# A change to a kernel

A Trainium2 kernel in raw Bass. Each change is traced through the code before it is run; then its result is given, and at the end why.

## The inputs

From the reference program:

~~~python
kernel_name = 'mk_adaln_ffn_d2_seqx_r4_f4bc80'
~~~

The reference program's inputs, by name, type and shape:

~~~text
x: float32 [32, 256, 256]
cond_8: float32 [32, 8]
L0_cond_W_up: float32 [8, 512, 256]
L0_cond_b_up: float32 [8, 512]
L0_cond_W_gate: float32 [8, 512, 256]
L0_cond_b_gate: float32 [8, 512]
L0_cond_W_down: float32 [8, 256, 512]
L0_cond_b_down: float32 [8, 256]
L0_ffn_attn_norm_w: float32 [256]
L0_ffn_ffn_norm_w: float32 [256]
L0_ffn_wq: float32 [256, 256]
L0_ffn_wk: float32 [64, 256]
L0_ffn_wv: float32 [64, 256]
L0_ffn_wo: float32 [256, 256]
L0_ffn_gate_w: float32 [8, 256]
L0_ffn_expert_w: float32 [8, 256, 256]
L1_cond_W_base: float32 [256, 256]
L1_cond_b_base: float32 [256]
L1_cond_As: float32 [8, 16, 256]
L1_cond_Bs: float32 [8, 256, 16]
L1_ffn_gate_w: float32 [16, 256]
L1_ffn_Wg: float32 [16, 512, 256]
L1_ffn_Wu: float32 [16, 512, 256]
L1_ffn_Wd: float32 [16, 256, 512]
L1_ffn_Ws_g: float32 [512, 256]
L1_ffn_Ws_u: float32 [512, 256]
L1_ffn_Ws_d: float32 [256, 512]
~~~

## The kernel

This version passes the check below. Parts that the changes do not touch are left out, as marked.

~~~python
from contextlib import ExitStack
import concourse.bass as bass
from concourse import mybir
F32 = mybir.dt.float32
F32R = mybir.dt.float32r
BF16 = mybir.dt.bfloat16
U32 = mybir.dt.uint32
ALU = mybir.AluOpType
ACT = mybir.ActivationFunctionType
AX_X = mybir.AxisListType.X
P = 128
B, S, D = 32, 256, 256
TT = S // P
KT = D // P
PAIRS = B // 2
# ... lines 16 to 41 left out
NH, NKV, HD = 16, 4, 16
G = NH // NKV
VW = NKV * HD
class AttentionConstants:
# ... lines 46 to 48 left out
    def __init__(self, nc, ctx, sem):
# ... lines 50 to 67 left out
        self.gate = sb("gate", [P, KT, 2 * EM], F32R)
# ... lines 69 to 78 left out
def cond_ffn_phase(nc, sem, x_t, w_ug, w_dn, cond, c0, at, norm_w, w_qk, w_v, w_o, ident_in, mask_in, route_consts):
    UG = 2 * KT * H0
    DN = HT0 * D
    with ExitStack() as ctx:
        def sb(name, shape, dt=F32):
            return ctx.enter_context(nc.sbuf_tensor(name, shape, dt))
        cond_sb = sb("cond_sb", [B, E0])
        cond_top = sb("cond_top", [B, 8])
        cond_arg = sb("cond_arg", [B, 8], U32)
        expert_col = sb("expert_col", [B, B])
        expert_t = sb("expert_t", [B, B])
        expert_row = sb("expert_row", [1, B], U32)
# ... lines 91 to 178 left out
        def _(act):
# ... lines 180 to 213 left out
            def attention_weights():
# ... lines 215 to 219 left out
                for t in range(KT):
# ... lines 221 to 223 left out
                    nc.scalar.activation(at.gate[:, t, 0:EM], at.gate_raw[:, t], ACT.Copy, scale=at.norm2[:, t:t + 1]).then_inc(at.w_hi_done, 1)
# ... lines 225 to 255 left out
        def _(dve):
# ... lines 257 to 305 left out
            def attention_weights():
                dve.wait_ge(at.w_hi_done, at.HIGHS)
                for t in range(KT):
                    for lo, raw, norm, hi in ((at.wqk_lo[:, t, 0:G], at.wqk_raw[:, t, 0:G], at.norm_q, at.wqk_hi[:, t, 0:G]),
                                              (at.wqk_lo[:, t, G], at.wqk_raw[:, t, G], at.norm, at.wqk_hi[:, t, G]),
                                              (at.wv[:, t, VW:2 * VW], at.wv_raw[:, t], at.norm, at.wv[:, t, 0:VW]),
                                              (at.gate[:, t, EM:2 * EM], at.gate_raw[:, t], at.norm2, at.gate[:, t, 0:EM])):
# ... lines 313 to 377 left out
REGION = B * S + P
TILES0 = B * S * 2 // P + EM
SORTED = EM * REGION + EM * P
RULES = 64 + EM * EM
def attention_phase(nc, sem, c0, at, x, sums, sorted_rows, routes, later_weights, ended):
    with ExitStack() as ctx:
# ... lines 384 to 406 left out
        v = [sb(f"v{n}", [P, TT, NKV, 32]) for n in range(4)]
        neg_max = [sb(f"neg_max{q}", [P, NKV, G]) for q in range(2)]
        shift = [sb(f"shift{q}", [NH, P]) for q in range(2)]
        weights_diag1 = [sb(f"weights_diag1_{p}", [P, NKV, G * P]) for p in range(2)]
        weights_diag0 = sb("weights_diag0", [P, NKV, G * P])
        weights_full = sb("weights_full", [P, NKV, G * P])
        ot_sb = [sb(f"ot_sb{q}", [P, G, P]) for q in range(2)]
        rinv = [sb(f"rinv{q}", [P, G, NKV]) for q in range(2)]
# ... lines 415 to 422 left out
        top_at = sb("top_at", [P, 2 * TT, 8], U32)
# ... lines 424 to 485 left out
        shift_in = [sem(f"shift_in{q}") for q in range(2)]
        turned_done = [sem(f"at_turned_done{g}") for g in range(NKV)]
        exp_done = sem("exp_done")
        kept_done = sem("kept_done")
        rinv_done = sem("rinv_done")
        o_hi_done = sem("o_hi_done")
        sum_done = sem("sum_done")
        sum_out = [sem(f"sum_out{n}") for n in range(4)]
        pick_step = sem("pick_step")
        odds_done = sem("odds_done")
        row_step = sem("row_step")
        scattered = [sem(f"scattered{p}") for p in range(2)]
        zeros_set = sem("zeros_set")
        zeros_out = sem("zeros_out")
        we_hi_done = sem("we_hi_done")
# ... lines 501 to 507 stand in the diff
            return i[0], i[1] + n
        def exists(b):
            return not isinstance(b[0], int) or 0 <= 4 * b[0] + b[1] < B
        def times(a, b, c):
            return (4 * a) * b[0] + (a * b[1] + c)
        def turn(b):
            return 2 * b[0] + b[1] // 2
        def turn4(b):
            return b[0] + b[1] // 4
        def pieces_ahead(order, name, i):
            names = [n for n, _, _ in order]
            if isinstance(i[0], int):
                at_i = 4 * i[0] + i[1]
                whole = sum(0 <= n + off < end for n in range(FIRST, at_i) for _, off, end in order)
                return whole + sum(0 <= at_i + off < end for _, off, end in order[:names.index(name)])
# ... lines 523 to 525 left out
        def per_b(name, i):
            return pieces_ahead(B_ORDER, name, i)
# ... lines 528 to 541 left out
        def even(i):
            return i[1] % 2 == 0
        def pair_times(a, b, c):
            return (2 * a) * b[0] + (a * ((b[1] - b[1] % 2) // 2) + c)
        def par(b):
            return (b[1] // 2) % 2
        def weight_parts(i):
            return range(2 * (i[1] - B - 1), 2 * (i[1] - B)) if isinstance(i[0], int) and B < i[1] <= B + 4 else ()
# ... lines 550 to 554 left out
        def _(sp):
# ... lines 556 to 558 left out
            def load_to_add(b):
                if exists(later(b, -2)):
# ... lines 561 to 585 left out
            def body(i):
# ... lines 587 to 592 left out
                if exists(i):
                    move_shift(i, 0)
                if exists(later(i, -1)):
                    load_to_add(later(i, -1))
                if exists(later(i, -3)):
                    store(later(i, -3))
                if exists(later(i, 4)):
                    load_to_normalise(later(i, 4))
                if exists(later(i, 1)):
# ... lines 602 to 604 left out
            for n in range(4):
                sp.wait_ge(sum_out[n], 16 * B // 4)
        @block.gpsimd
        def _(pool):
            def roots(b):
                pool.wait_ge(msq_done, times(1, b, 1))
                until(pool, normed_done, times(2, b, 0))
                nc.gpsimd.tensor_tensor(rstd[:], msq[:], minus_half[:, 0:TT], ALU.pow).then_inc(rstd_done, 1)
            def roots2(b):
                pool.wait_ge(msq2_done, pair_times(1, b, 1))
                until(pool, pick_step, pair_times(PICKS, b, -PICKS))
                nc.gpsimd.tensor_tensor(rstd2[par(b)][:], msq2[:], minus_half[:], ALU.pow).then_inc(rstd2_done, 1)
            def keep_earlier(b, q):
                tile = weights_diag1[b[1] % 2] if q else weights_diag0
                for g in range(NKV):
                    pool.wait_ge(exp_done, times(12, b, (0 if q else 4) + g + 1))
                    alone(pool)
                    part = tile[:, g, :].rearrange("p (j s) -> p j s", j=G)
                    nc.gpsimd.affine_select(part, part, [[0, G], [1, P]], ALU.is_ge, 0.0, base=0, channel_multiplier=-1).then_inc(kept_done, 1)
            def scatter(b, t):
                if t == 0:
                    pool.wait_ge(row_step, pair_times(ROWS, b, 3))
                    alone(pool)
                for n in range(2):
                    to = bass.IndirectOffsetOnAxis(ap=row_now[par(b)][:, TT * (b[1] % 2) + t, n:n + 1], axis=0)
                    nc.gpsimd.indirect_dma_start(out=sorted_rows, out_offset=to, in_=h_sb[b[1] % 4][:, t, :], in_offset=None).then_inc(scattered[b[1] % 2], 16)
            def add_x(b):
                pool.wait_ge(a_free, per_a("out_proj", later(b, 2)) + 1)
                pool.wait_ge(x_in[b[1] % 4], 16 * turn4(b) + 16)
                nc.gpsimd.tensor_tensor(x_sb[b[1] % 4][:], x_sb[b[1] % 4][:], h_sb[b[1] % 4][:], ALU.add).then_inc(sum_done, 1)
# ... lines 635 to 651 stand in the diff
                nc.gpsimd.memset(v[n][:], 0.0).then_inc(set_done, 1)
            pool.wait_ge(set_done, 5)
            for n in range(4):
                nc.gpsimd.memset(v[n][:, :, :, HD:HD + 1], 1.0).then_inc(set_done, 1)
            pool.wait_ge(set_done, 9)
            over_batches(pool, body)
            for p in range(2):
                pool.wait_ge(scattered[p], 16 * 2 * TT * B // 2)
        @block.scalar
        def _(act):
            def square_sums(b):
                act.wait_ge(c0n_in[b[1] % 2], 16 * turn(b) + 16)
                until(act, msq_done, times(1, b, 0))
                for t in range(TT):
                    until(act, ssq_done, times(2, b, t))
                    nc.scalar.activation(squares[:], c0n[b[1] % 2][:, t, :], ACT.Square, accum_out=ssq[:, t:t + 1]).then_inc(ssq_done, 1)
            def square_sums2(i, b):
                act.wait_ge(a_free, per_a("out_proj", i) + 1)
                until(act, msq2_done, pair_times(1, b, -1))
                for t in range(TT):
                    until(act, ssq2_done, times(2, b, t))
                    column = TT * (b[1] % 2) + t
                    nc.scalar.activation(squares2[:], h_sb[b[1] % 4][:, t, :], ACT.Square, accum_out=ssq2[par(b)][:, column:column + 1]).then_inc(ssq2_done, 1)
            def normalise(b):
# ... lines 676 to 688 stand in the diff
                nc.scalar.activation(ot_sb[q][:].rearrange("p j s -> p (j s)"), piece_a[:], ACT.Copy).then_inc(a_free, 1)
            def norm_high(i):
                act.wait_ge(norm_t_done, times(1, i, 3))
                nc.scalar.activation(nt_hi[:].rearrange("p k s -> p (k s)"), piece_b[:], ACT.Copy).then_inc(nt_hi_done, 1)
            def h_high(i):
                act.wait_ge(h_t_done, times(1, i, -1))
                nc.scalar.activation(ht_hi[:].rearrange("p k s -> p (k s)"), piece_b[:], ACT.Copy).then_inc(ht_hi_done, 1)
            def out_high(i):
                act.wait_ge(out_t_done, times(1, i, 0))
                nc.scalar.activation(o_hi[:].rearrange("p k s -> p (k s)"), piece_b[:], ACT.Copy).then_inc(o_hi_done, 1)
            def keep_q(i):
                act.wait_ge(queries_done, times(2, i, 6))
                nc.scalar.activation(q_t[(i[1] + 2) % 4][:, 2:4, :], piece_a[:].rearrange("p (j s) -> p j s", j=2), ACT.Copy).then_inc(a_free, 1)
            def keep_shift(i):
                act.wait_ge(max_t_done, times(2, i, 3))
# ... lines 704 to 737 stand in the diff
                                         scale=at.norm2[:, part // 4:part // 4 + 1]).then_inc(we_hi_done, 1)
            over_batches(act, body)
        @block.vector
        def _(dve):
            def maxima(b, r, g):
                dve.wait_ge(scores_done, times(12, b, 4 * r + g + 1))
                bank_ = slot(2 * r + 1, g)[:]
                if r < 2:
                    out, src = neg_max[1][:, g, 2 * r:2 * r + 2], bank_.rearrange("p (j s) -> p j s", j=2)
                else:
                    out, src = neg_max[0][:, g, :], bank_.rearrange("p (j s) -> p j s", j=G)
                nc.vector.tensor_reduce(out, src, AX_X, ALU.max, negate=True).then_inc(max_done, 1)
            def keep_shift(i):
                dve.wait_ge(max_t_done, times(2, i, 2))
                nc.vector.tensor_copy(shift[0][:], piece_b[0:NH, 0:P]).then_inc(b_free, 1)
            def by_head():
                return piece_a[:].rearrange("p (j g c) -> p j g c", j=G, g=NKV)
            def inverse_sums(i, q):
                dve.wait_ge(heads_done, times(2, i, q - 1))
                nc.vector.reciprocal(rinv[q][:].unsqueeze(3), by_head()[:, :, :, HD:HD + 1]).then_inc(rinv_done, 1)
            def divide(i, q):
                dve.wait_ge(rinv_done, times(2, later(i, -1), 2 if q else 1))
                out = o[:, q, :].rearrange("p (g j d) -> p j g d", g=NKV, j=G)
                nc.vector.tensor_tensor(out, by_head()[:, :, :, 0:HD], rinv[q][:].unsqueeze(3).broadcast_to([P, G, NKV, HD]), ALU.mult).then_inc(a_free, 1)
            def low_part(lo, hi):
                return nc.vector.tensor_tensor(lo[:].rearrange("p k s -> p (k s)"), piece_b[:], hi[:].rearrange("p k s -> p (k s)").bitcast(F32), ALU.subtract)
            def norm_low(i):
                dve.wait_ge(nt_hi_done, times(1, i, 3))
                low_part(nt_lo, nt_hi).then_inc(b_free, 1)
            def h_low(i):
                dve.wait_ge(ht_hi_done, times(1, i, -1))
                low_part(ht_lo, ht_hi).then_inc(b_free, 1)
            def out_low(i):
                dve.wait_ge(o_hi_done, times(1, i, 0))
                low_part(o_lo, o_hi).then_inc(b_free, 1)
            def keep_kv(i):
                n = (i[1] + 2) % 4
                dve.wait_ge(kv_done, times(1, i, 3))
                nc.vector.tensor_scalar(k_t[n][:], piece_b[:, 0:S], one_rows[:], None, ALU.add)
                both = piece_b[:, S:512].rearrange("p (t a g d) -> p t g d a", t=TT, a=2, g=NKV)
                for t in range(TT):
                    part = nc.vector.tensor_reduce(v[n][:, t, :, 0:HD], both[:, t], AX_X, ALU.add)
                part.then_inc(b_free, 1)
            def keep_q(i):
                dve.wait_ge(queries_done, times(2, i, 5))
                nc.vector.tensor_copy(q_t[(i[1] + 2) % 4][:, 0:2, :], piece_a[:].rearrange("p (j s) -> p j s", j=2)).then_inc(a_free, 1)
            def mean_squares(b):
                dve.wait_ge(ssq_done, times(2, b, 2))
                until(dve, rstd_done, times(1, b, 0))
                nc.vector.tensor_scalar(msq[:], ssq[:], 1.0 / D, EPS, ALU.mult, ALU.add).then_inc(msq_done, 1)
            def mean_squares2(b):
                dve.wait_ge(ssq2_done, pair_times(4, b, 4))
                until(dve, rstd2_done, pair_times(1, b, 0))
                nc.vector.tensor_scalar(msq2[:], ssq2[par(b)][:], 1.0 / D, EPS, ALU.mult, ALU.add).then_inc(msq2_done, 1)
# ... lines 792 to 796 left out
                until(dve, scattered[b[1] % 2], 64 * turn(later(b, -2)))
                nc.vector.tensor_tensor(h_sb[b[1] % 4][:].rearrange("p t d -> p (t d)"), piece_a[:], c0r[b[1] % 2][:].rearrange("p t d -> p (t d)"), ALU.add).then_inc(a_free, 1)
            def best(b, t):
                if t == 0:
                    dve.wait_ge(b_free, per_b("route", later(b, 3)) + 1)
                    alone(dve)
                nc.vector.max(top[:, t, :], logits[par(b)][:, t, :]).then_inc(pick_step, 1)
            def best_at(b, t):
                dve.wait_ge(pick_step, pair_times(PICKS, b, t + 1))
                alone(dve)
                nc.vector.max_index(top_at[:, t, :], top[:, t, :], logits[par(b)][:, t, :]).then_inc(pick_step, 1)
            def logit_gap(b):
                nc.vector.tensor_tensor(gap[:], top[:, :, 1], top[:, :, 0], ALU.subtract).then_inc(pick_step, 1)
            def scaled_gap(b):
                dve.wait_ge(pick_step, pair_times(PICKS, b, 9))
                dve.wait_ge(rstd2_done, pair_times(1, b, 1))
                nc.vector.tensor_tensor(gap_n[:], gap[:], rstd2[par(b)][:], ALU.mult).then_inc(pick_step, 1)
            def mark(b):
# ... lines 815 to 821 stand in the diff
                dve.wait_ge(odds_done, pair_times(1, b, 1))
                nc.vector.tensor_tensor(odds1[:], odds[:], ones[:], ALU.add).then_inc(pick_step, 1)
            def first_share(b):
                dve.wait_ge(pick_step, pair_times(PICKS, b, 13))
                nc.vector.reciprocal(share[:], odds1[:]).then_inc(pick_step, 1)
            def scaled_odds(b):
                nc.vector.tensor_tensor(odds_n[:], odds[:], rstd2[par(b)][:], ALU.mult).then_inc(pick_step, 1)
            def keep_shares(b):
                dve.wait_ge(pick_step, pair_times(PICKS, b, 15))
                alone(dve)
                own = routes.share[:, bass.ds(pair_times(4 * TT, b, 0), 4 * TT)].rearrange("p (t n) -> p t n", n=2)
                nc.vector.tensor_tensor(own[:, :, 0], share[:], rstd2[par(b)][:], ALU.mult).then_inc(pick_step, 1)
                nc.vector.tensor_tensor(own[:, :, 1], share[:], odds_n[:], ALU.mult).then_inc(pick_step, 1)
            def keep_logits(i):
                b = later(i, -2)
                dve.wait_ge(gate_done, times(1, i, -1))
                at_ = TT * (b[1] % 2)
                nc.vector.tensor_reduce(logits[par(b)][:, at_:at_ + TT, :], piece_b[:, 0:TT * 2 * EM].rearrange("p (t a e) -> p t e a", t=TT, a=2), AX_X, ALU.add).then_inc(b_free, 1)
            def advance_rows(i):
                b = later(i, -4)
                if exists(later(i, -2)):
                    dve.wait_ge(gate_done, times(1, i, -1))
                else:
                    dve.wait_ge(prefix_done, pair_times(1, b, 1))
                ahead = at.region[:] if is_at(i, 4) else next_row[1 - par(b)][:, 2 * TT, :]
                step = nc.vector.tensor_tensor(next_row[par(b)][:], piece_b[:, 256:256 + (2 * TT + 1) * EM].rearrange("p (t e) -> p t e", e=EM),
                                               ahead.unsqueeze(1).broadcast_to([P, 2 * TT + 1, EM]), ALU.add)
                if not exists(later(i, -2)):
                    step.then_inc(b_free, 1)
            def pick_rows(b):
                dve.wait_ge(b_free, per_b("route", later(b, 4)) + 1)
                nc.vector.tensor_tensor(own_rows[:], one_hot[par(b)][:], next_row[par(b)][:, 0:2 * TT, :].unsqueeze(2).broadcast_to([P, 2 * TT, 2, EM]),
                                        ALU.mult).then_inc(row_step, 1)
            def sum_rows(b):
                dve.wait_ge(row_step, pair_times(ROWS, b, 1))
                nc.vector.tensor_reduce(row[:], own_rows[:], AX_X, ALU.add).then_inc(row_step, 1)
            def rows_to_scatter(b):
                dve.wait_ge(row_step, pair_times(ROWS, b, 2))
                for n in range(2):
                    until(dve, scattered[n], pair_times(64, b, -64))
                nc.vector.tensor_tensor(row_now[par(b)][:], row[:], nothing[:], ALU.add).then_inc(row_step, 1)
            def keep_rows(b):
                alone(dve)
                nc.vector.tensor_tensor(routes.row[:, bass.ds(pair_times(4 * TT, b, 0), 4 * TT)], row[:].rearrange("p t n -> p (t n)"),
                                        nothing[:].rearrange("p t n -> p (t n)"), ALU.add).then_inc(row_step, 1)
            def list_tiles():
# ... lines 868 to 871 left out
                dve.wait_ge(b_free, per_b("route", (0, B + 2)) + 1)
# ... lines 873 to 889 left out
                nc.vector.tensor_reduce(tile_expert[:], passed[:], AX_X, ALU.add).then_inc(list_step, 1)
                dve.wait_ge(list_step, 9)
                nc.vector.tensor_reduce(tile_skip[:], passed_rows[:], AX_X, ALU.add).then_inc(list_step, 1)
                dve.wait_ge(list_step, 10)
                nc.vector.scalar_tensor_tensor(out=tile_digit[:], in0=tile_expert[:], scalar=float(EM - 1), in1=digit, op0=ALU.min, op1=ALU.mult).then_inc(list_step, 1)
                dve.wait_ge(list_step, 11)
                nc.vector.scalar_tensor_tensor(out=tile_row[:], in0=tile_skip[:], scalar=1.0 / P, in1=index, op0=ALU.mult, op1=ALU.add).then_inc(list_step, 1)
                dve.wait_ge(list_step, 13)
                nc.vector.tensor_reduce(experts_word[:], tile_digit[:].rearrange("p (w n) -> p w n", n=8), AX_X, ALU.add).then_inc(list_step, 1)
                nc.vector.tensor_tensor(tile_part[:], tile_row[:], half, ALU.mult).then_inc(list_step, 1)
                dve.wait_ge(list_step, 15)
                nc.vector.tensor_reduce(rows_word[:], tile_part[:].rearrange("p (w n) -> p w n", n=2), AX_X, ALU.add).then_inc(list_step, 1)
                nc.vector.tensor_copy(routes.tile_experts[:], experts_word[:]).then_inc(list_step, 1)
                dve.wait_ge(list_step, 16)
# ... lines 904 to 999 stand in the diff
                    dve.wait_ge(we_hi_done, part + 1)
                    nc.vector.scalar_tensor_tensor(out=part_of(routes.we_lo, part), in0=part_of(routes.we, part), scalar=at.norm2[:, part // 4:part // 4 + 1],
                                                   in1=part_of(routes.we_hi, part).bitcast(F32), op0=ALU.mult, op1=ALU.subtract).then_inc(we_lo_done, 1)
            nc.vector.memset(one_rows[:], 0.0).then_inc(ones_done, 1)
            nc.vector.memset(ones[:], 1.0).then_inc(ones_done, 1)
            nc.vector.memset(nothing[:], 0.0).then_inc(ones_done, 1)
            dve.wait_ge(ones_done, 3)
            for g in range(NKV):
                nc.vector.memset(one_rows[32 * g:32 * g + 1, :], 1.0).then_inc(ones_done, 1)
            dve.wait_ge(ones_done, 3 + NKV)
            dve.wait_ge(set_done, 9)
            over_batches(dve, body)
            dve.wait_ge(list_step, 18)
            dve.wait_ge(we_lo_done, 8)
        @block.tensor
        def _(pe):
            def ring_free(b_max, b_exp):
                until(pe, max_done, no_more_than(b_max, 12 * B))
                until(pe, exp_done, no_more_than(b_exp, 12 * B))
            def scores(i, r):
                b = later(i, 1)
                if r == 0:
                    ring_free(times(12, i, 12), times(12, i, 2))
                    until(pe, b_free, per_b("kv", later(i, -1)) + 1)
                elif r == 1:
                    ring_free(times(12, i, 16), times(12, i, 6))
                    until(pe, a_free, per_a("q_b", later(i, -1)) + 1)
# ... lines 1027 to 1031 left out
                for c, j in enumerate(heads_):
                    for g in range(NKV):
# ... lines 1034 to 1036 left out
                for g in range(NKV):
                    out = slot(2 * r + 1, g)[:].rearrange("p (c s) -> p c s", s=keys)[:, :, q * P:(q + 1) * P]
                    nc.tensor.matmul(out, at.identb[:], at.maskb[:, 0:len(heads_), :], start=False, stop=True).then_inc(scores_done, 1)
            def turned_scores(i, r):
# ... lines 1041 to 1050 left out
                for g in range(NKV):
# ... lines 1052 to 1058 left out
            def values(i, q):
# ... lines 1060 to 1068 left out
                for c, (tile, k) in enumerate(parts):
                    for g in range(NKV):
# ... lines 1071 to 1089 left out
            def turn_norm(i):
                take_b("norm_t", i)
                pe.wait_ge(normed_done, times(2, i, 6))
                turn_rows(normed).then_inc(norm_t_done, 1)
            def turn_h(i):
                b = later(i, -2)
                take_b("h_t", i)
                pe.wait_ge(a_free, per_a("out_proj", i) + 1)
                turn_rows(h_sb[b[1] % 4]).then_inc(h_t_done, 1)
            def turn_out(i):
                take_b("out_t", i)
                pe.wait_ge(a_free, per_a("heads_q1", i) + 1)
                turn_rows(o).then_inc(out_t_done, 1)
            def keys_values(i):
                take_b("kv", i)
# ... lines 1105 to 1121 left out
            def queries(i, name, heads_):
                take_a(name, i)
                for c, j in enumerate(heads_):
                    for k in range(KT):
                        last = exact_product(nc, piece_a[:, c * S:(c + 1) * S], (at.wqk_hi[:, k, j, :], at.wqk_lo[:, k, j, :]),
                                             (nt_hi[:, k, :], nt_lo[:, k, :]), k == 0, k == KT - 1)
                last.then_inc(queries_done, 1)
            def project_out(i):
                take_a("out_proj", i)
                pe.wait_ge(b_free, per_b("out_t", later(i, -1)) + 1)
                for t in range(TT):
                    toks = slice(t * P, (t + 1) * P)
                    for k in range(KT):
                        last = exact_product(nc, piece_a[:, t * D:(t + 1) * D], (o_hi[:, k, toks], o_lo[:, k, toks]),
                                             (at.wo_hi[:, k, :], at.wo_lo[:, k, :]), k == 0, k == KT - 1)
                last.then_inc(out_proj_done, 1)
# ... lines 1138 to 1144 stand in the diff
                    nc.tensor.matmul(piece_b[:, 256 + (t + 1) * EM:256 + tiles * EM], at.ones[:],
                                     chosen[:, t, :].unsqueeze(1).broadcast_to([P, tiles - 1 - t, EM]), start=False, stop=False)
                for t in range(tiles):
                    last = nc.tensor.matmul(piece_b[:, 256 + tiles * EM:256 + (tiles + 1) * EM], at.ones[:], chosen[:, t, :], start=False, stop=(t == tiles - 1))
                last.then_inc(prefix_done, 1)
            def gate(i, first):
                if first:
                    take_b("route", i)
                pe.wait_ge(b_free, per_b("h_t", i) + 1)
                for t in range(TT):
                    toks = slice(t * P, (t + 1) * P)
                    c = t * 2 * EM
                    beside(piece_b[:, c:c + 2 * EM], EM, (ht_hi, ht_lo), toks, at.gate, True)
                    last = beside_last(piece_b[:, c:c + 2 * EM], EM, (ht_hi, ht_lo), toks, at.gate)
# ... lines 1159 to 1180 stand in the diff
                if has_scores:
                    scores(i, 1)
                if has_before:
# ... lines 1184 to 1202 stand in the diff
                    values(i, 0)
            pe.wait_ge(at.const_in, 16 * at.LOADS)
            pe.wait_ge(at.w_hi_done, at.HIGHS)
            pe.wait_ge(at.w_lo_done, at.LOWS)
            over_batches(pe, body)
class Routes:
    def __init__(self, nc, ctx, we_in):
        def sb(name, shape, dt=F32):
            return ctx.enter_context(nc.sbuf_tensor(name, shape, dt))
        self.we_in = we_in
        self.share = sb("share_all", [P, B * TT * 2])
        self.row = sb("row_all", [P, B * TT * 2])
        self.row_at = sb("row_at", [P, B * TT * 2], U32)
        self.gap_rows = sb("gap_rows", [P, EM])
        self.tile_experts = sb("tile_experts", [1, TILES0 // 8], U32)
# ... lines 1218 to 1222 left out
def sorted_tiles_phase(nc, sem, sorted_rows, results, routes, ident, ended):
    STEPS = TILES0 // 2
    with ExitStack() as ctx:
# ... lines 1226 to 1235 left out
        beyond = sb("so_beyond", [P, B * TT * 2])
        closed = [sb(f"so_closed{p}", [P, B * TT * 2]) for p in range(2)]
# ... lines 1238 to 1262 left out
        def exists(s):
            return not isinstance(s[0], int) or s[1] < STEPS
# ... lines 1265 to 1288 left out
        def _(act):
# ... lines 1290 to 1300 left out
            def body(s):
                if exists(ahead(s, 2)):
# ... lines 1303 to 1323 left out
        def _(pe):
# ... lines 1325 to 1343 left out
            def body(s):
# ... lines 1345 to 1347 left out
                if exists(ahead(s, 2)):
# ... lines 1349 to 1358 left out
def lora_shared_phase(nc, sem, sums, results, routes, x1, cond_er, w_base, b_base, a_er, b_er, gate_w, gu_raw, dn_raw, shared_in, ident_in, hs, logits, out):
    GU = 2 * KT * H1
    DN = HT1 * D
    with ExitStack() as ctx:
# ... lines 1363 to 1367 left out
        cond_sb = sb("lo_cond", [ER, B])
# ... lines 1369 to 1569 left out
        def _(dve):
# ... lines 1571 to 1620 left out
            def keep_logits(j, par):
                i = 2 * j + par
                dve.wait_ge(route_done, i + 1)
                alone(dve)
                nc.vector.tensor_copy(logits[:, :, bass.ds(i * E1, E1)],
                                      side[:, 0, 0:TT * E1].rearrange("p (t e) -> p t e", t=TT)).then_inc(logits_set, 1)
# ... lines 1627 to 1658 left out
            def body(j, par, has_prev, has_next):
# ... lines 1660 to 1662 left out
                keep_logits(j, par)
# ... lines 1664 to 1684 left out
        def _(pe):
# ... lines 1686 to 1723 left out
            def route(j, par):
# ... lines 1725 to 1733 left out
            def gate(j, par, q):
                until(pe, gelu_done, 2 * (2 * j + par) - 1 + q)
                slices(gate_ps[q], 0, par, q).then_inc(gate_done, 1)
# ... lines 1737 to 1764 left out
            def body(j, par, has_prev, has_next):
                route(j, par)
                if has_next:
                    turn_x1(*after(j, par))
                gate(j, par, 0)
# ... lines 1770 to 1777 left out
                gate(j, par, 1)
# ... lines 1779 to 1786 left out
GROUPS = B * E1 // P
GB = B // GROUPS
# ... lines 1789 to 1791 left out
def topk_phase(nc, sem, logits, first_row, ident_in, slot_row, slot_weight):
    ROWS = TT * B
    with ExitStack() as ctx:
# ... lines 1795 to 1803 left out
        scores = sb("scores", [P, TT, B * E1])
# ... lines 1805 to 2176 left out
def block_program(nc, t):
    with ExitStack() as ctx:
# ... lines 2179 to 2182 left out
        c0 = scratch("c0", [B, P, TT, D])
        sums = scratch("sums", [B, P, TT, D])
        sorted_rows = scratch("sorted_rows", [SORTED, D])
        results = scratch("results", [TILES0 * P, D])
        x1 = scratch("x1", [B, P, TT, D])
        hs = scratch("hs", [B, S, D])
# ... lines 2189 to 2209 left out
        logits = ctx.enter_context(nc.sbuf_tensor("route_logits", [P, TT, B * E1], F32))
# ... lines 2211 to 2218 left out
def lay_out(inputs):
# ... lines 2220 to 2232 left out
    later = np.arange(P)[None, :] > np.arange(P)[:, None]
    q_rows = np.zeros((G, NKV, 32, D), np.float32)
    q_rows[:, :, 1:HD + 1] = a[F0 + "wq"].reshape(NKV, G, HD, D).swapaxes(0, 1)
    k_rows = np.zeros((1, NKV, 32, D), np.float32)
    k_rows[0, :, 1:HD + 1] = a[F0 + "wk"].reshape(NKV, HD, D)
    d = {
        "x_t": x.reshape(B, S, KT, P).transpose(0, 3, 2, 1),
        "x": x.reshape(B, TT, P, D).transpose(0, 2, 1, 3),
# ... lines 2241 to 2268 left out
        "first_row": np.repeat(S * np.arange(B, dtype=np.float32).reshape(GROUPS, GB).T, E1, axis=0),
    }
    return {n: np.ascontiguousarray(v) for n, v in d.items()}
def kernel(**inputs):
# ... lines 2273 to 2280 left out
    t["out"] = nc.dram_tensor("out", [B, S, D], F32, kind="ExternalOutput").ap()
# ... lines 2282 to 2284 left out
~~~

## The check

Each version is built for the chip and then run in the instruction-level simulator with its race detector on. The run must end, and the outputs must be finite and agree with the reference within bounds. A version can fail by a data race, a semaphore race, a deadlock, NaN or inf, wrong values, a read of memory that it has not written, or a refusal by the build. The simulator fills memory that was never written with NaN and refuses most reads of bytes that still belong to an earlier tile. The race detector takes semaphore waits and drains, with what follows from them, as order. Queue order serves between TensorE's matmuls and transposes, except in the row-tile case below; on another engine it does not order a compute instruction's write after an earlier compute instruction's read, whatever the distance. It also counts as data races, when nothing orders them, two engines on one PSUM bank and 32-partition quadrant, reads included; two matmuls from different row tiles of one tiling mode into one bank and quadrant; and two Pool instructions in which different Q7 cores both read or both write the same 16 partitions, the cores being counted from each operand's start partition. A wait on an engine's compute instruction covers its earlier compute instructions. Most reads of SBUF or PSUM bytes last written under another tensor's name are refused, padding included.

## Change 1, to the kernel above

~~~diff
--- before.py
+++ after.py
@@ -501,7 +501,7 @@
         we_lo_done = sem("we_lo_done")
         list_step = sem("list_step")
         A_ORDER = (("out_proj", -2, B), ("values_q1", -1, B), ("heads_q0", -1, B), ("heads_q1", -1, B), ("q_a", 2, B), ("q_b", 2, B), ("values_q0", 0, B))
-        B_ORDER = (("shift_q0", 0, B), ("norm_t", 2, B), ("h_t", -2, B), ("kv", 2, B), ("shift_q1", 1, B), ("route", -2, B + 1), ("out_t", -1, B))
+        B_ORDER = (("shift_q0", 0, B), ("norm_t", 2, B), ("h_t", -2, B), ("kv", 2, B), ("route", -2, B + 1), ("shift_q1", 1, B), ("out_t", -1, B))
         FIRST, LAST = -3, B + 4
         PICKS, ROWS = 17, 4
         def later(i, n):
@@ -635,17 +635,18 @@
             def body(i):
                 if exists(i):
                     keep_earlier(i, 1)
-                for t in range(TT):
-                    if exists(later(i, -5)):
-                        scatter(later(i, -5), t)
-                    if t == 0 and exists(i):
-                        keep_earlier(i, 0)
+                if exists(later(i, -5)):
+                    scatter(later(i, -5), 0)
+                if exists(later(i, 3)):
+                    roots(later(i, 3))
+                if even(i) and exists(later(i, -4)):
+                    roots2(later(i, -4))
+                if exists(i):
+                    keep_earlier(i, 0)
+                if exists(later(i, -5)):
+                    scatter(later(i, -5), 1)
                 if exists(later(i, -2)):
                     add_x(later(i, -2))
-                if even(i) and exists(later(i, -4)):
-                    roots2(later(i, -4))
-                if exists(later(i, 3)):
-                    roots(later(i, 3))
             nc.gpsimd.memset(zeros[:], 0.0).then_inc(zeros_set, 1)
             nc.gpsimd.memset(minus_half[:], -0.5).then_inc(set_done, 1)
             for n in range(4):
@@ -676,13 +677,13 @@
                 act.wait_ge(rstd_done, times(1, b, 1))
                 for t in range(TT):
                     nc.scalar.activation(normed[:, t, :], c0n[b[1] % 2][:, t, :], ACT.Copy, scale=rstd[:, t:t + 1]).then_inc(normed_done, 1)
-            def exps(b, r):
+            def exps(b, r, groups):
                 tile = (weights_diag1[b[1] % 2], weights_diag0, weights_full)[r]
-                for g in range(NKV):
+                for g in groups:
                     act.wait_ge(turned_done[g], times(3, b, r + 1))
                     nc.scalar.activation(tile[:, g, :], slot(2 * r, g)[:], ACT.Exp).then_inc(exp_done, 1)
             def second_odds(b):
-                act.wait_ge(pick_step, pair_times(PICKS, b, 10))
+                act.wait_ge(pick_step, pair_times(PICKS, b, 12))
                 nc.scalar.activation(odds[:], gap_n[:], ACT.Exp).then_inc(odds_done, 1)
             def empty_values(i, q):
                 act.wait_ge(values_done[q], times(NKV, later(i, -q), NKV))
@@ -704,34 +705,41 @@
                 nc.scalar.activation(shift[1][:], piece_b[0:NH, 0:P], ACT.Copy).then_inc(b_free, 1)
             def body(i):
                 has, has_before, has_next = exists(i), exists(later(i, -1)), exists(later(i, 2))
+                has_h = exists(later(i, -2))
                 if has:
-                    exps(i, 0)
-                if has_before:
-                    empty_values(i, 1)
-                if has_next:
-                    norm_high(i)
-                if has:
-                    exps(i, 1)
-                if exists(later(i, -2)):
-                    h_high(i)
+                    exps(i, 0, (0, 1))
                 if exists(later(i, 3)):
                     square_sums(later(i, 3))
                 if has:
-                    exps(i, 2)
+                    exps(i, 0, (2, 3))
+                if has_next:
+                    norm_high(i)
+                if has_before:
+                    empty_values(i, 1)
+                if has:
+                    exps(i, 1, (0, 1))
+                if has_h:
+                    h_high(i)
+                if has:
+                    exps(i, 1, (2, 3))
+                if has_h:
+                    square_sums2(i, later(i, -2))
+                if has:
+                    exps(i, 2, (0, 1))
+                if even(i) and exists(later(i, -4)):
+                    second_odds(later(i, -4))
+                if has:
+                    exps(i, 2, (2, 3))
                 if exists(later(i, 1)):
                     keep_shift(i)
-                if exists(later(i, -2)):
-                    square_sums2(i, later(i, -2))
-                if even(i) and exists(later(i, -4)):
-                    second_odds(later(i, -4))
                 if has_next:
                     keep_q(i)
+                if exists(later(i, 3)):
+                    normalise(later(i, 3))
                 if has_before:
                     out_high(i)
                 if has:
                     empty_values(i, 0)
-                if exists(later(i, 3)):
-                    normalise(later(i, 3))
                 for part in weight_parts(i):
                     act.wait_ge(routes.we_in, 16)
                     nc.scalar.activation(part_of(routes.we_hi, part), part_of(routes.we, part), ACT.Copy,
@@ -815,7 +823,7 @@
                 nc.vector.tensor_tensor(one_hot[par(b)][:], at.iota[:].unsqueeze(1).unsqueeze(1).broadcast_to([P, 2 * TT, 2, EM]),
                                         top_at[:, :, 0:2].unsqueeze(3).broadcast_to([P, 2 * TT, 2, EM]), ALU.is_equal).then_inc(pick_step, 1)
             def mark_both(b):
-                dve.wait_ge(pick_step, pair_times(PICKS, b, 11))
+                dve.wait_ge(pick_step, pair_times(PICKS, b, 10))
                 until(dve, prefix_done, pair_times(1, b, 0))
                 nc.vector.tensor_tensor(chosen[:], one_hot[par(b)][:, :, 0, :], one_hot[par(b)][:, :, 1, :], ALU.add).then_inc(pick_step, 1)
             def odds_and_one(b):
@@ -904,96 +912,90 @@
                 nc.vector.tensor_copy(routes.tile_rows[:], rows_word[:]).then_inc(list_step, 1)
             def body(i):
                 has, has_before, has_next, has_scores = exists(i), exists(later(i, -1)), exists(later(i, 2)), exists(later(i, 1))
+                has_h, has_norm = exists(later(i, -2)), exists(later(i, 3))
                 s, m_pick, m_rows = later(i, 1), later(i, -4), later(i, -5)
                 picks, rows_ = even(i) and exists(m_pick), not even(i) and exists(m_rows)
-                if exists(later(i, -2)):
+                if picks:
+                    for t in range(2 * TT):
+                        best(m_pick, t)
+                if rows_:
+                    pick_rows(m_rows)
+                if has_h:
                     residual(i)
+                if rows_:
+                    sum_rows(m_rows)
                 if has:
                     keep_shift(i)
                 if rows_:
-                    pick_rows(m_rows)
+                    rows_to_scatter(m_rows)
+                if picks:
+                    for t in range(2 * TT):
+                        best_at(m_pick, t)
                 if has_scores:
                     maxima(s, 0, 0)
-                if rows_:
-                    sum_rows(m_rows)
                 if picks:
-                    best(m_pick, 0)
+                    mean_squares2(m_pick)
                 if has_scores:
                     maxima(s, 0, 1)
-                if rows_:
-                    rows_to_scatter(m_rows)
-                if picks:
-                    best(m_pick, 1)
-                    mean_squares2(m_pick)
+                if has_next:
+                    norm_low(i)
                 if has_scores:
                     maxima(s, 0, 2)
+                    maxima(s, 0, 3)
                 if rows_:
                     keep_rows(m_rows)
-                if picks:
-                    best(m_pick, 2)
-                if has_scores:
-                    maxima(s, 0, 3)
-                if picks:
-                    best(m_pick, 3)
-                    best_at(m_pick, 0)
-                if has_next:
-                    norm_low(i)
-                if picks:
-                    best_at(m_pick, 1)
-                if exists(later(i, -2)):
-                    h_low(i)
-                if picks:
-                    best_at(m_pick, 2)
+                if has_norm:
+                    mean_squares(later(i, 3))
                 if has_before:
                     inverse_sums(i, 0)
                 if picks:
-                    best_at(m_pick, 3)
+                    logit_gap(m_pick)
+                    mark(m_pick)
                 if has_before:
                     divide(i, 0)
+                if has_h:
+                    h_low(i)
                 if has_scores:
                     maxima(s, 1, 0)
+                if has_before:
+                    inverse_sums(i, 1)
                 if picks:
-                    logit_gap(m_pick)
+                    mark_both(m_pick)
+                if has_before:
+                    divide(i, 1)
                 if has_scores:
                     maxima(s, 1, 1)
+                if has_next:
+                    keep_kv(i)
                 if picks:
                     scaled_gap(m_pick)
-                    mark(m_pick)
+                if has_next:
+                    keep_q(i)
                 if has_scores:
                     maxima(s, 1, 2)
+                    maxima(s, 1, 3)
                 if picks:
-                    mark_both(m_pick)
-                if has_scores:
-                    maxima(s, 1, 3)
-                if has_before:
-                    inverse_sums(i, 1)
-                if exists(later(i, 3)):
-                    mean_squares(later(i, 3))
-                if has_before:
-                    divide(i, 1)
-                if has_next:
-                    keep_kv(i)
-                    keep_q(i)
+                    advance_rows(i)
+                if has_h:
+                    keep_logits(i)
+                if picks:
+                    odds_and_one(m_pick)
                 if has_scores:
                     maxima(s, 2, 0)
                 if picks:
-                    odds_and_one(m_pick)
+                    first_share(m_pick)
                 if has_scores:
                     maxima(s, 2, 1)
                 if picks:
-                    first_share(m_pick)
                     scaled_odds(m_pick)
+                if has_before:
+                    out_low(i)
                 if has_scores:
                     maxima(s, 2, 2)
-                    maxima(s, 2, 3)
-                if picks:
-                    advance_rows(i)
-                if exists(later(i, -2)):
-                    keep_logits(i)
-                if has_before:
-                    out_low(i)
                 if picks:
                     keep_shares(m_pick)
+                if has_scores:
+                    maxima(s, 2, 3)
                 if is_at(i, B + 3):
                     list_tiles()
                 for part in weight_parts(i):
@@ -1138,7 +1140,7 @@
             def prefix(i):
                 b = later(i, -4)
                 take_b("route", i)
-                pe.wait_ge(pick_step, pair_times(PICKS, b, 12))
+                pe.wait_ge(pick_step, pair_times(PICKS, b, 11))
                 tiles = 2 * TT
                 nc.tensor.matmul(piece_b[:, 256:256 + tiles * EM], at.earlier[:], chosen[:].rearrange("p t e -> p (t e)"), start=True, stop=False)
                 for t in range(tiles - 1):
@@ -1159,22 +1161,22 @@
                 last.then_inc(gate_done, 1)
             def body(i):
                 has, has_before, has_next, has_scores = exists(i), exists(later(i, -1)), exists(later(i, 2)), exists(later(i, 1))
-                picks = even(i) and exists(later(i, -4))
+                has_h, picks = exists(later(i, -2)), even(i) and exists(later(i, -4))
                 if has:
                     turned_scores(i, 0)
-                if exists(later(i, -2)):
+                if has_h:
                     project_out(i)
                 if has:
                     turn_max(i, 0)
                 if has_scores:
                     scores(i, 0)
+                if has_next:
+                    turn_norm(i)
                 if has_before:
                     values(i, 1)
-                if has_next:
-                    turn_norm(i)
                 if has:
                     turned_scores(i, 1)
-                if exists(later(i, -2)):
+                if has_h:
                     turn_h(i)
                 if has_before:
                     heads(i, 0)
@@ -1184,19 +1186,18 @@
                     heads(i, 1)
                 if has_next:
                     keys_values(i)
+                    queries(i, "q_a", (0, 1))
                 if has:
                     turned_scores(i, 2)
-                if has_next:
-                    queries(i, "q_a", (0, 1))
+                if picks:
+                    prefix(i)
+                if has_h:
+                    gate(i, not picks)
+                if has_next:
+                    queries(i, "q_b", (2, 3))
                 if has_scores:
                     turn_max(i, 1)
                     scores(i, 2)
-                if has_next:
-                    queries(i, "q_b", (2, 3))
-                if picks:
-                    prefix(i)
-                if exists(later(i, -2)):
-                    gate(i, not picks)
                 if has_before:
                     turn_out(i)
                 if has:
~~~

### Trace

1. Hunks in order.
 - `B_ORDER`: "route" moves ahead of "shift_q1" (turns on `piece_b`, counts of `b_free`).
 - Pool `body`: `roots` and `roots2` move before `keep_earlier(i, 0)`.
 - ACT: `exps` takes groups; `second_odds` waits for 12 instead of 10; `body` is reordered.
 - DVE: `mark_both` waits for 10 instead of 11; `body` is widely reordered (`top`, `top_at`, `gap`, `one_hot`, `chosen`, `pick_step`, `row_step`, `b_free`, `a_free`).
 - PE: `prefix` waits for 11 instead of 12; `body` puts `prefix`/`gate` before `queries(q_b)` and `turn_max(i, 1)`.

2. `B_ORDER` against the code. PE now takes `piece_b` as turn_max 0, norm_t, h_t, kv, prefix/gate, turn_max 1, turn_out. That is the new list exactly. The releases on DVE/ACT run `keep_shift`, `norm_low`, `h_low`, `keep_kv`, `keep_logits`, ACT `keep_shift`, `out_low`. `best` and `pick_rows` compute their counts through `per_b`, so they follow the new list. A_ORDER needs out_proj, values_q1, heads, q_a, q_b, values_q0, and PE still issues them so.

3. Do the `pick_step` numbers fit? New DVE order: best 1-4, best_at 5-8, logit_gap 9, mark 10, mark_both 11, scaled_gap 12, odds_and_one 13, first_share 14, scaled_odds 15, keep_shares 16-17. The total is 17 = PICKS. `second_odds` at 12 gets gap_n, `mark_both` at 10 gets one_hot, `prefix` at 11 gets chosen. `scaled_gap` at 9, `first_share` at 13 and `keep_shares` at 15 still name the right producers.

4. Pool: can `roots(i+3)` before `keep_earlier(i, 0)` stall everything? It needs `msq_done` from `mean_squares(i+3)`, which needs `ssq_done` from ACT `square_sums`, now after `exps(i, 0, (0, 1))`. DVE reaches `mean_squares` after `maxima(s,0,3)` and `norm_low`. `scores(i, 0)` needs `times(12, i, 2)` exps, which are those first two. `norm_high` follows `exps(i, 0, (2,3))` and needs only `turn_norm`. None of these waits on `keep_earlier(i, 0)` of the same trip in the printed lines. `roots2` needs `mean_squares2`, which DVE issues even earlier.

5. ACT `second_odds` before `exps(i, 2, (2, 3))`: `scaled_gap` on DVE follows `keep_kv`, so it needs `keys_values`, `heads(i,1)` and `scores(i,1)`. `scores(i,1)` asks exps up to `times(12, i, 6)`, that is `exps(i, 1, (0, 1))`, earlier on ACT. `empty_values(i,1)` and `h_high` are earlier too. No cycle appears. `scores(i,2)`, whose ring lines are partly left out, follows `exps(i,2,(0,1))` in any case.

6. ACT `normalise` before `out_high` waits `rstd_done`, supplied in step 4; `turn_out` does not feed it. The printed `normalise` lines keep their waits.

7. Now each pick function at its new neighbours. `logit_gap` has no wait. It reads `top`, written by `best`; `best_at(b, 3)` waits `pick_step` 4, so all four `best` are covered.

8. `mark` also has no wait: its body is only `nc.vector.tensor_tensor(one_hot[par(b)][:], ..., top_at[:, :, 0:2]..., ALU.is_equal)`. Line 814 is `def mark(b):` and 815 is that instruction, so nothing is hidden between them. It reads all of `top_at`, written by `best_at` 0-3 on the same engine. Before the change `scaled_gap` stood directly ahead of it, with `dve.wait_ge(pick_step, pair_times(PICKS, b, 9))`, which covered 5-8. Now `scaled_gap` comes after `mark`. What else orders `best_at(3)` before `mark`?

9. Middle trip, i = 10: `norm_low(10)` is issued after `best_at(3)` and increments `b_free`. PE `turn_h` takes the next turn on `piece_b`, so by the turn order it follows that release. `heads(i,0)` follows `turn_h` on PE. DVE `inverse_sums(i, 0)` then waits `heads_done` before `mark`. A wait on an engine's compute instruction covers its earlier compute instructions, so `best_at(3)` is ordered transitively. Middle trips close by this chain.

10. Last trips. Picks exist for even i with i-4 < 32, so up to i = 34 (m_pick = 30). At i = 34: `has` (34), `has_before` (33), `has_next` (36), `has_scores` (35), `has_h` (32) and `has_norm` (37) are all false. DVE issues best x4, best_at x4, `mean_squares2`, `logit_gap`, `mark`. `mean_squares2` waits `ssq2_done` at `pair_times(4, b, 4)`, from square sums of batches 30 and 31, issued by trip 33; and `rstd2_done` at `pair_times(1, b, 0)`, the previous pair's root. Both were satisfied by work that does not depend on this trip's `best_at`. So neither orders `best_at(3)` before `mark`.

11. Does `alone(dve)` help? Its definition is left out. Its calls sit in `best` at t == 0 and before each `max_index` in `best_at`. Even as a drain, the last one stands before `best_at(3)` and can cover only `best_at` 0-2. `mean_squares2`, `logit_gap` and `mark` do not call it. The write of `top_at[:, 3, :]` by `best_at(30, 3)` stays unordered with `mark`'s read.

12. Does queue order suffice? The Trainium skill's VectorE page says the pipeline flush does not make a same-engine read after write safe, and that a wait is the order AWS's compiler asks for; it also reports that one intervening instruction removed the staleness in its measurement. Here `mean_squares2` and `logit_gap` intervene, so values would likely be right, but the detector counts waits and drains as order, and queue order only for TensorE. That is a data race, not wrong values.

13. Trips 30 and 32 also lack `norm_low` (`has_next` is i+2 < 32). There `turn_h`, if present, follows only `keep_shift`, which DVE issues before `best_at`. The `heads_done` wait then carries nothing later than that, so the same gap appears at i = 30 on the printed lines.

14. Remaining places. `keep_rows` reads `row`, covered by `rows_to_scatter` waiting for ROWS 2. `chosen` is guarded by `until(dve, prefix_done, ...)`. `gap_n` is overwritten only after `odds_and_one` waited `odds_done` of the pair before. `rinv` has two buffers. These close.

15. Weighing: counts, turns and absence of cycles hold. The loss of the wait for 9 before `mark` is certain in program order on the tail trips and first bites near i = 30. A detector lenient about a read after two intervening DVE instructions is the main doubt. The forecast is a data race on `top_at`.

Verdict before the run: it fails with a data race (chance of passing: 22 in 100).

### Result

The version failed with a data race.

~~~text
RaceCondition: Single-core race (core 0)
READ(top_at) without proper synchronization with prior op WRITE(top_at) which is DVE instruction #1524, but this READ is only synchronized with DVE instructions through #1523.
Prior Instruction I-5286 : DVE MaxIndex out=[dt.uint32@top_at_set:[[32, 128], [1, 8]]] in=[dt.float32@top_set:[[32, 128], [1, 8]], dt.float32@logits0_set:[[32, 128], [1, 8]]]  update:S[pick_step]++1
Current Instruction I-5302 : DVE TensorTensor out=[dt.float32@one_hot0_set:[[64, 128], [1, 64]]] in=[dt.float32@expert_iota_set:[[8, 128], [0, 4], [0, 2], [1, 8]], dt.uint32@top_at_set:[[32, 128], [8, 4], [1, 2], [0, 8]]] op=AluOpType.is_equal  update:S[pick_step]++1
~~~

## Trying a fix

Steps 8 and 13 found it. MaxIndex is the first `best_at`, DVE #1524; the `is_equal` TensorTensor is `mark`, ordered only through #1523. `logits0` and `one_hot0` mean `par(b)` 0, so likely b = 28 in trip 32. `mark` must itself wait for `pick_step` 9.

~~~diff
--- before.py
+++ after.py
@@ -821,4 +821,5 @@
                 nc.vector.tensor_tensor(gap_n[:], gap[:], rstd2[par(b)][:], ALU.mult).then_inc(pick_step, 1)
             def mark(b):
+                dve.wait_ge(pick_step, pair_times(PICKS, b, 9))
                 nc.vector.tensor_tensor(one_hot[par(b)][:], at.iota[:].unsqueeze(1).unsqueeze(1).broadcast_to([P, 2 * TT, 2, EM]),
                                         top_at[:, :, 0:2].unsqueeze(3).broadcast_to([P, 2 * TT, 2, EM]), ALU.is_equal).then_inc(pick_step, 1)
~~~

The wait counts `best` 1-4, `best_at` 5-8 and `logit_gap` 9, all issued before `mark`, so every column of `top_at` is covered in every trip and no cycle can form. No increment is added, so 10, 11 and 12 keep their meaning. The main risk is a second fault in the tail trips or in a left-out line that this race hid; the other printed pick and row waits close. Chance of passing: 86 in 100.

The patched version passed the check.

The run confirms that the wait orders the pair in every trip that the simulator ran and that no second fault was hidden; the patched version was not run on a chip. It cures the fault for the check and keeps the whole reorder. The cause's "must itself wait for `pick_step` 9" asks too much: 8 is already the increment of `best_at(3)`. At 9 `mark` also waits for `logit_gap`, whose `gap` it does not read.

## Why change 1 failed

The deciding rule is the check's: off TensorE, only waits and drains order such a pair. Before the change the wait for 9 in `scaled_gap`, directly ahead, protected the read. The Trainium skill says the pipeline flush leaves a same-engine read after write unsafe, but one intervening VectorE instruction removed staleness in its measurement. Here `mean_squares2` and `logit_gap` intervene.

On a chip. Only the checker objects to this; by the code and the pages no harm to the result on a chip follows (not run).

The trace in hindsight. The verdict of a data race on `top_at` was right, and step 8 decided it.

Step 13 is false in "follows only `keep_shift`" for i = 32: batch 32 does not exist, so `keep_shift` is not issued there, and the DVE instruction that `turn_h` follows is `residual`.

Its "the same gap appears at i = 30", and step 15's "first bites near i = 30", are not borne out: batch 26 would write `one_hot1`, while the message names `one_hot0`. Step 13 also rested on left-out `turned_scores` lines.

The doubt in step 15 about a lenient detector is settled: intervening DVE instructions do not count as order. Step 11 left `alone` open; the message shows that no drain covered the last write. Its list of calls also omits those in `keep_shares` and `keep_rows`, neither of which stands between `best_at(3)` and `mark`. Step 8 is false in "reads all of `top_at`": the quoted slice `top_at[:, :, 0:2]` takes two of the eight columns for each t, which still overlaps every `best_at` write.

The patched version's pass bears out steps 2 to 6: with `mark` ordered, no wrong count, turn or cycle showed.

To carry over. When instructions off TensorE are reordered, check for each operand that the instruction's own waits do not cover which earlier wait or drain covered it, and repeat the check on tail trips where conditional neighbours and their indirect orderings drop out.
